# A change to a kernel

A Trainium2 kernel in raw Bass. Each change is traced through the code before it is run; then its result is given, and at the end why.

## The kernel

This version passes the check below. Parts that the changes do not touch are left out, as marked.

~~~python
from contextlib import ExitStack
import concourse.bass as bass
from concourse import mybir
ALU = mybir.AluOpType
ACT = mybir.ActivationFunctionType
AX_X = mybir.AxisListType.X
F32 = mybir.dt.float32
F32R = mybir.dt.float32r
U32 = mybir.dt.uint32
I32 = mybir.dt.int32
P = 128
BANK = 512
QUAD = 32
QUADS = P // QUAD
# ... lines 15 to 19 left out
HI, LO = 0, 1
# ... lines 21 to 30 left out
    def cut(self, *shape):
        n = 1
        for d in shape:
            n *= d
        piece = self.tensor[:, self.at:self.at + n]
        self.at += n
        assert self.at <= self.width, (self.at, self.width)
        if len(shape) == 1:
            return piece
        names = "abcd"[:len(shape)]
        return piece.rearrange(f"p ({' '.join(names)}) -> p {' '.join(names)}",
                               **dict(zip(names, shape)))
def build(nc, x, attn_w, Wq, Wk, Wv, Wo, out_w, mlp_w, Wgate, Wup, Wdown, w_gate, w_up, w_down, out):
# ... lines 44 to 46 left out
    KD = D // P
# ... lines 48 to 54 left out
    CH = BANK // P
    TB = CH * P
    HALVES = tokens // TB
    BLOCKS = batches * HALVES
    STEPS = HALVES * H
    assert HALVES == 2 and H == 8 and CH == 4 and KD == 2 and FT == 2 * CH
# ... lines 61 to 65 left out
    assert KD == HALVES
    x_blocks = x.rearrange("b (s c p) d -> (b s) p c d", p=P, c=CH)
    out_blocks = out.rearrange("b (s c p) d -> (b s) p c d", p=P, c=CH)
    kept = nc.dram_tensor("kept", (BLOCKS, P, CH, ROW), F32).ap()
# ... lines 70 to 75 stand in the diff
    kept_w4 = [nc.dram_tensor(f"kept_w4_{m}", (P, PIECE4[m]), F32).ap() for m in range(len(PIECE_OF))]
    ctx = ExitStack()
    with ctx:
        def sb(name, shape, dt):
            return ctx.enter_context(nc.sbuf_tensor(name, shape, dt))
        def sem(name):
            return ctx.enter_context(nc.semaphore(name))
# ... lines 83 to 96 left out
        hT = r_h[:, :].rearrange("p (s a k t) -> p s a k t", s=2, a=2, k=KD)
# ... lines 98 to 105 left out
        ident = sb("ident", [P, P], F32)
        causal = sb("causal", [P, 1, P], F32)
        nw_attn = sb("nw_attn", [P, KD], F32)
        nw_mlp = sb("nw_mlp", [P, KD], F32)
# ... lines 110 to 116 stand in the diff
        v_sb = one.cut(2, CH, BANK)
        xn = one.cut(2, CH, D)
        h_sb = one.cut(CH, D)
        qT_at = one.at
        qT = one.cut(2, TB)
        factors = qT[:, 1, :].rearrange("p (c n) -> p c n", c=CH)
        kT = one.cut(TB)
        not_yet = one.at
        k_tok = one.cut(CH, P)
        attn = one.cut(CH, P)
        oT = one.cut(CH, P)
# ... lines 128 to 130 left out
        x2 = one.cut(CH, ROW)
        x2_end = one.at
        state = one.cut(CH - 1, P)
        carry = one.cut(H, P)
        assert one.at - not_yet >= 2 * WCOLS
        v_at = CH * D
        raw_w = [work[:, at:at + WCOLS].rearrange("p (k n) -> p k n", k=KD)
                 for at in (v_at + WCOLS, v_at, not_yet)]
        stats = one.cut(CH, 6)
# ... lines 140 to 146 stand in the diff
        down4_at = one.at
        w4_tile = one.cut(max(PIECE4))
        w4_scale = one.cut(3, max(PIECE4) // FP4_GROUP)
        grid_x = x_in.rearrange("p c d -> p (c d)")
        h_flat = h_sb.rearrange("p c d -> p (c d)")
        assert one.at - down4_at >= N4P and max(PIECE4) <= CH * D
        assert one.at - out_at >= WCOLS
        raw_out = work[:, out_at:out_at + WCOLS].rearrange("p (h n) -> p h n", h=H)
        leaving = one.cut(QUADS, 2, CH * QUAD)
        arriving = r_gate4[:, 0:2 * TB].bitcast(F32).rearrange("p (a i x) -> p a i x", a=QUADS, i=2)
# ... lines 157 to 161 left out
        def landed(tile, k):
            return tile.rearrange("p (b k c t) -> p k c b t", b=QUADS, k=KD, c=CH)[:, k]
        def turned4_sb(tile):
            return tile.rearrange("p a (f t) -> p f a t", t=QUAD)
        def as_tokens(row):
            return row.rearrange("p (c b t) -> p c b t", c=CH, b=QUADS)
        def in_quads(tile):
            return tile.rearrange("p (a x) -> p a x", a=QUADS)
# ... lines 170 to 204 left out
        ps = ctx.enter_context(nc.psum_tensor("ps", [P, 8, BANK], F32))
        s_const = sem("s_const")
        def split_product(pe, out_ap, weight, activation, kinds, first, last, skip=False):
            for n, (wp, ap) in enumerate(PRODUCTS):
# ... lines 209 to 211 left out
                done = pe.matmul(out_ap, a, b, start=first and n == 0, stop=last and n == 2,
                                 skip_group_check=skip)
# ... lines 214 to 220 stand in the diff
        DVE_CENTRES = 1
        FIRST_V_BANKS = (B_O, B_STATE, B_TURN, B_Y)
# ... lines 223 to 229 left out
        gu_loaded, gu_hi, gu_ready = sem("wgate_up_loaded"), sem("wgate_up_hi"), sem("wgate_up_ready")
# ... lines 231 to 233 left out
        x_loaded, xn_ready = sem("x_loaded"), sem("xn_ready")
        first_x = [sem(f"first_x_chunk{c}_loaded") for c in range(CH)]
        centred_by_dve, centred_by_act, diagonal = sem("first_x_centred_by_dve"), sem("first_x_centred_by_act"), sem("factor_diagonal")
        minus_mean = sem("minus_mean_ready")
# ... lines 238 to 243 stand in the diff
        k_perm_ready, k_tok_ready = sem("k_perm_ready"), sem("k_tok_ready")
        leaving_clear, moved_out, moved_in = sem("leaving_clear"), sem("moved_out"), sem("moved_in")
        oT_ready, k_turned = sem("oT_ready"), sem("k_turned")
        scores_done, attn_ready = sem("scores_done"), sem("attn_ready")
# ... lines 248 to 260 left out
            return sum(updates(i) for i in range(j))
        UPDATES = updates_before(STEPS)
# ... lines 263 to 269 stand in the diff
        QUANTIZE = 9
        PIECES = len(PIECE_OF)
# ... lines 272 to 303 left out
        def banks4(n, c, e):
            if n == 0 and c == 0:
                return ((B_GATE, B_SCORE), (B_GATE4, B_UP4))[e]
            return B_GATE4, UP4_BANKS[e]
        with nc.Block() as block:
            @block.sync
            def _(sp):
                for c in range(CH):
                    sp.dma_start(x_in[:, c, :], x_blocks[0][:, c, :]).then_inc(first_x[c], 16)
                def load_weight(i):
                    n, c0, c1 = w_parts[i]
                    w = projections[n][0].rearrange("(k p) n -> p k n", p=P)
# ... lines 316 to 322 stand in the diff
                    else:
                        sp.wait_ge(moved_in, 16 * QUADS * (value - 1))
                        sp.wait_ge(k_perm_ready, value)
                    if o is not None:
                        sp.wait_ge(o_norm_ready, o)
# ... lines 328 to 333 stand in the diff
                        sp.wait_ge(oT_ready, turned_o)
                    sp.wait_ge(moved_out, 16 * value)
# ... lines 336 to 348 stand in the diff
                        sp.wait_ge(gu_ready, n + 1)
                        if n:
                            sp.wait_ge(xq_stored, 16 * n)
                        else:
                            sp.wait_ge(h_turned, KD)
# ... lines 354 to 359 left out
                    if h == CH and 3 <= n <= PIECES:
                        sp.wait_ge(piece_ready, n)
                        sp.dma_start(kept_w4[n - 1], h_flat[:, 0:PIECE4[n - 1]]).then_inc(piece_stored, 16)
                    if h == (CH if n == BLOCKS - 1 else H - 1):
                        if n + 2 < BLOCKS:
                            sp.wait_ge(x_rounded, n + 1)
                            sp.dma_start(x_in, x_blocks[n + 2]).then_inc(x_loaded, 16)
                        sp.wait_ge(xq_ready, n + 1)
                        sp.dma_start(kept_xq[n].rearrange("a p x -> p a x"), in_quads(h_flat)).then_inc(xq_stored, 16)
# ... lines 369 to 393 left out
                def load_piece(m, quads):
                    i, k = PIECE_OF[m]
                    for a in quads:
# ... lines 397 to 405 left out
                        for f in range(T4 // 2):
# ... lines 407 to 409 left out
                            sp.dma_start(rows[:, f], w[:, :, at:at + QUAD]).then_inc(piece_loaded, 16)
                def load_turned(to, quads, done_sem):
                    for q in range(QUADS):
                        sp.dma_start(in_quads(to)[q * QUAD:(q + 1) * QUAD],
                                     quads[q].rearrange("(b p) x -> p b x", b=QUADS)).then_inc(done_sem, 16)
                exchange(1, again=False)
                sp.wait_ge(xn_ready, 1)
                sp.dma_start(x_in, x_blocks[1]).then_inc(x_loaded, 16)
# ... lines 418 to 434 left out
                def exchange4(m):
# ... lines 436 to 444 left out
                    for q in range(QUADS):
                        sp.dma_start(landing[q * QUAD:(q + 1) * QUAD],
                                     through[q].rearrange("(b p) x -> p b x", b=QUADS)).then_inc(hq_loaded, 16)
# ... lines 448 to 486 left out
            def _(pool):
                pool.memset(ident[:, :], 0.0).then_inc(s_const, 1)
# ... lines 489 to 500 left out
                for n in range(BLOCKS - 1):
                    pool.wait_ge(sum_read, n + 2)
                    for c in range(CH):
                        pool.wait_ge(g4_ready, n * CH + c + 2)
                        pool.tensor_tensor(res[:, c, :], res[:, c, :], g4[:, c, :], ALU.mult).then_inc(product_ready, 1)
# ... lines 506 to 508 left out
                        done = pool.tensor_tensor(res[:, c, :], res[:, c, :], xb[:, c, :], ALU.add)
# ... lines 510 to 520 stand in the diff
                                             lambda a: hT[:, parity, a, k, :], "weight stationary",
                                             k == 0, k == KD - 1)
                    done.then_inc(done_sem, 1)
                def values(half, c, parity, bank=B_V):
                    for k in range(KD):
                        done = split_product(pe, ps[:, bank, :], lambda a: wv[:, a, k, half * BANK:(half + 1) * BANK],
                                             lambda a: hT[:, parity, a, k, c * P:(c + 1) * P],
                                             "activation stationary", k == 0, k == KD - 1)
                    done.then_inc(v_done, 1)
# ... lines 530 to 548 left out
                for k in range(KD):
# ... lines 550 to 555 left out
                    done.then_inc(h_turned, 1)
                pe.wait_ge(w_ready, 1)
                for k in range(KD):
                    pe.wait_ge(hT_hi, k + 1)
# ... lines 560 to 562 left out
                for k in range(KD):
                    pe.wait_ge(hT_ready, k + 1)
# ... lines 565 to 598 left out
                def score_and_project(b, j, final):
                    t0, n0 = b * STEPS, b * HALVES
                    h, s = j % H, j // H
                    h_next, s_next = (j + 1) % H, ((j + 1) // H) % HALVES
                    last = j == STEPS - 1
                    ahead = not (final and s == HALVES - 1)
                    pe.wait_ge(k_ready, t0 + j + 1)
                    pe.wait_ge(q_ready, t0 + j + 1)
                    if final and last:
# ... lines 608 to 615 stand in the diff
                    done.then_inc(scores_done, 1)
                    if final and last:
                        pe.wait_ge(w4_ready, 2 * KD)
                        gate_up4(0, 0, (0,), (0,))
                    else:
                        pe.wait_ge(k_perm_ready, t0 + j + 1)
                        if (b, j) == (0, 0):
                            pe.wait_ge(w_ready, 4)
                        project(wk, B_K, h_next, s_next, k_done)
                        if (b, j) == (0, 0):
                            pe.wait_ge(w_ready, 5)
                        project(wq, B_Q, h_next, s_next, q_done)
# ... lines 628 to 634 stand in the diff
                    h, s = j % H, j // H
                    ahead = not (final and s == HALVES - 1)
# ... lines 637 to 639 left out
                        pe.wait_ge(state_ready, b * UPDATES + updates_before(j))
                    for c in range(updates(j)):
# ... lines 642 to 654 stand in the diff
                        pe.wait_ge(o_norm_by_act, min(t0 + j, (batches - 1) * STEPS + PLAIN))
                    for c in range(CH):
# ... lines 657 to 665 left out
                    if not first or j >= LAG:
                        if (j - LAG) % H == 0:
                            pe.wait_ge(x2_summed, n0 + s + 1)
# ... lines 669 to 674 stand in the diff
                    score_and_project(0, j, False)
                    attend(0, j, True, False)
# ... lines 677 to 756 left out
                pe.wait_ge(attn_ready, batches * STEPS)
# ... lines 758 to 763 left out
                pe.wait_ge(gu_ready, BLOCKS + 1)
# ... lines 765 to 790 left out
            @block.scalar
# ... lines 792 to 807 stand in the diff
                def copy_q(value, slot):
                    act.wait_ge(q_done, value)
                    act.activation(qT[:, slot, :], ps[:, B_Q, :], ACT.Copy).then_inc(q_ready, 1)
                def copy_k(value):
                    act.wait_ge(k_done, value)
                    act.activation(kT, ps[:, B_K, :], ACT.Copy).then_inc(k_ready, 1)
                def permute_k(value):
                    act.wait_ge(k_done, value)
                    act.activation(k_perm,
                                   ps[:, B_K, :].rearrange("p (c b t) -> p c b t", b=QUADS, t=QUAD), ACT.Copy)\
                       .then_inc(k_perm_ready, 1)
                def copy_v(value, half, c, bank=B_V):
                    act.wait_ge(v_done, value)
                    act.activation(v_sb[:, half, c, :], ps[:, bank, :], ACT.Copy).then_inc(v_ready, 1)
                def o_hi(value):
                    act.wait_ge(oT_ready, value)
                    act.activation(onT[:, HI, :], oT.rearrange("p c n -> p (c n)"), ACT.Copy).then_inc(onT_hi, 1)
                def last_o_hi(value):
                    act.wait_ge(o_turned, value)
                    act.activation(onT[:, HI, :], ps[:, B_TURN, :], ACT.Copy).then_inc(onT_hi, 1)
# ... lines 828 to 845 left out
                def first_state(value, before):
# ... lines 847 to 850 left out
                    act.activation(state[:, 0, :], ps[:, B_STATE, 0:P], ACT.Copy).then_inc(state_ready, 1)
                def x2_squares(value):
                    act.wait_ge(x2_summed, value)
                    for c in range(CH):
                        done = act.activation(squares16[:, c, :], x2[:, c, 0:D], ACT.Square,
                                              accum_out=small[:, XS, c:c + 1])
                    done.then_inc(x2_sq_ready, 1)
                def x2_root(value):
                    act.wait_ge(x2_sq_ready, value)
                    act.activation(small[:, XR, :], small[:, XS, :], ACT.Sqrt, scale=1.0 / D, bias=eps[:, 0:1])\
                       .then_inc(x2_root_ready, 1)
# ... lines 862 to 868 stand in the diff
                        act.wait_ge(w4_ready, PIECES)
                    for c in range(CH):
                        done = act.activation(to[:, c * D:(c + 1) * D], x2[:, c, 0:D], ACT.Copy, scale=x2[:, c, D:D + 1])
                    done.then_inc(h2_ready, 1)
                def xT_hi_of(n, turns):
                    for r in turns:
# ... lines 875 to 877 left out
                        if k == 0:
                            act.wait_ge(loaded, 16 * QUADS * (n + 1))
# ... lines 880 to 885 left out
                def weights4_hi(m, turned_piece):
# ... lines 887 to 890 left out
                    act.activation(to, turned_piece, ACT.Copy).then_inc(w4_hi, 1)
                def weight_hi(i):
                    n, c0, c1 = w_parts[i]
                    act.wait_ge(w_loaded[i], 16)
                    act.activation(projections[n][1][:, HI, :, c0:c1], raw_w[n][:, :, c0:c1], ACT.Copy).then_inc(w_hi, 1)
# ... lines 896 to 900 left out
                def wgate_up_hi(b, s):
                    act.wait_ge(gu_loaded, 32 * (b * HALVES + s) + 32)
                    act.activation(r_gate_up[:, HI, :, s, b * PIECE:(b + 1) * PIECE], gu_piece, ACT.Copy,
                                   scale=nw_mlp[:, s:s + 1])\
                       .then_inc(gu_hi, 1)
                for j, nw in enumerate((attn_w, mlp_w)):
                    act.dma_start((nw_attn, nw_mlp)[j][:, :], nw.rearrange("(k p) -> p k", p=P),
# ... lines 908 to 913 left out
                for c in range(DVE_CENTRES, CH):
                    done = act.activation(h_sb[:, c, :], x_in[:, c, :], ACT.Identity, bias=small[:, XS, c:c + 1])
                    done.then_inc(centred_by_act, 1)
# ... lines 917 to 924 stand in the diff
                weight_hi(3)
# ... lines 926 to 928 left out
                copy_v(1, 0, 0, FIRST_V_BANKS[0])
                weight_hi(5)
                for c in range(1, CH):
                    copy_v(c + 1, 0, c, FIRST_V_BANKS[c])
                def attention(b, j, first, final):
                    t0, n0 = b * STEPS, b * HALVES
                    h, s = j % H, j // H
                    last = j == STEPS - 1
                    ahead = not (final and s == HALVES - 1)
                    if final and last:
                        act.wait_ge(k_turned, 1)
                        act.wait_ge(ds_done, t0 + j)
                        act.activation(k_tok, chunks(ps[:, B_K, :]), ACT.Copy).then_inc(k_tok_ready, 1)
                        last_o_hi(1)
                    else:
                        if not (final and j == STEPS - LAG):
# ... lines 945 to 947 left out
                        if final and j == STEPS - LAG:
                            xT_hi_of(0, range(KD))
# ... lines 950 to 956 stand in the diff
                    if s == 0:
                        first_state(t0 + j + 1, b * UPDATES + updates_before(j))
                    if first and j in (1, 2):
                        weight_out_hi(j - 1)
                    if h == 1:
                        wgate_up_hi(b, s)
# ... lines 963 to 971 stand in the diff
                        normed_h2(n0 + s + 1, grid_x)
                    if final and j == STEPS - LAG:
# ... lines 974 to 978 left out
                    if final and last:
# ... lines 980 to 983 left out
                        last_o_hi(LAG)
# ... lines 985 to 994 stand in the diff
                    for j in range(ROLL, STEPS):
# ... lines 996 to 1007 left out
                def hmT_hi(n, f):
                    act.wait_ge(hm_ready, n * FT + f + 1)
                    act.activation(hmT[:, f % 2, HI, :], hm, ACT.Copy).then_inc(hm_hi, 1)
                def hq(m):
                    act.wait_ge(hq_loaded, 16 * QUADS * (m + 1))
# ... lines 1013 to 1036 left out
                def wdown_hi_of(i):
# ... lines 1038 to 1040 left out
                    act.activation(wdown[:, HI, part, :], raw_wdown[:, part, :], ACT.Copy).then_inc(wdown_hi, 1)
# ... lines 1042 to 1081 left out
            def _(dve):
                def settled(ins, mine):
                    ins.then_inc(dve1, 1)
                    dve.wait_ge(dve1, mine.next())
# ... lines 1086 to 1093 left out
                def ln_stats(parity, n, mine):
# ... lines 1095 to 1107 left out
                    dve.tensor_scalar(ln[:, LNA, 1, :], var, 1.0 + EPS, EPS * EPS, ALU.mult, ALU.add)\
                       .then_inc(ln_arg_ready, 1)
                def ln_roots(parity, n, mine):
                    dve.wait_ge(ln_root_ready, n + 1)
                    y, u = ln[:, LNY, :, :], ln[:, LNU, :, :]
                    settled(dve.reciprocal(y, ln[:, LNR, :, :]), mine)
                    settled(dve.tensor_tensor(u, y, y, ALU.mult), mine)
                    settled(dve.scalar_tensor_tensor(u, u, -0.5, ln[:, LNA, :, :], ALU.mult, ALU.mult), mine)
                    settled(dve.scalar_tensor_tensor(ln_factor[:, parity, :, :], u, 1.5, y, ALU.add, ALU.mult), mine)
                def rms_factor(parity, mine):
# ... lines 1118 to 1133 stand in the diff
                                      ALU.subtract).then_inc(onT_ready, 1)
                def last_o_lo(value):
                    dve.wait_ge(onT_hi, value)
                    dve.tensor_tensor(onT[:, LO, :], ps[:, B_TURN, :], onT[:, HI, :].bitcast(F32), ALU.subtract)\
                       .then_inc(onT_ready, 1)
                def residual(parity, value):
                    dve.wait_ge(y_done, value)
                    dve.wait_ge(x2_stored, value * 16)
                    dve.tensor_tensor(x2[:, :, 0:D], ps[:, B_Y:B_Y + 2, :].rearrange("p a (c d) -> p (a c) d", d=D),
                                      xn[:, parity, :, :], ALU.add).then_inc(x2_summed, 1)
# ... lines 1144 to 1148 left out
                def weight_lo(i):
# ... lines 1150 to 1152 left out
                    dve.tensor_tensor(lo, raw_w[n][:, :, c0:c1], hi.bitcast(F32), ALU.subtract).then_inc(w_ready, 1)
                def weight_out_lo(i):
                    dve.wait_ge(w_hi, W_OUT + i + 1)
                    heads = slice(i * CH, (i + 1) * CH)
                    dve.scalar_tensor_tensor(wo[:, LO, heads, :], raw_out[:, heads, :], nw_out[:, 0:1],
                                             wo[:, HI, heads, :].bitcast(F32), ALU.mult, ALU.subtract).then_inc(w_ready, 1)
                def wgate_up_lo(b, s):
                    dve.wait_ge(gu_hi, b * HALVES + s + 1)
                    hi, lo = (r_gate_up[:, part, :, s, b * PIECE:(b + 1) * PIECE] for part in (HI, LO))
                    dve.scalar_tensor_tensor(lo, gu_piece, nw_mlp[:, s:s + 1], hi.bitcast(F32),
                                             ALU.mult, ALU.subtract).then_inc(gu_ready, 1)
# ... lines 1164 to 1183 left out
                def turn_blocks(to, data, done_sem):
                    for k in range(KD):
                        done = dve.transpose(turned(to, k), by_quads(data, k))
                    done.then_inc(done_sem, 1)
                before = Tally(0)
                ln_stats(0, 0, before)
                dve.tensor_scalar(small[:, XS, :], mv[:, 0, :, 0], -1.0, None, ALU.mult).then_inc(minus_mean, 1)
                dve.sem_inc(gu_ready, 1)
                for c in range(DVE_CENTRES):
                    done = dve.tensor_scalar(h_sb[:, c, :], x_in[:, c, :], mv[:, 0, c, 0:1], None, ALU.subtract)
# ... lines 1194 to 1196 left out
                for c in range(CH):
                    dve.tensor_scalar(factors[:, c, :], ident[:, :], ln_factor[:, 0, 1, c:c + 1], None, ALU.mult)\
                       .then_inc(diagonal, 1)
# ... lines 1200 to 1207 stand in the diff
                    dve.wait_ge(moved_in, 16 * QUADS * value)
                    dve.transpose(k_tok.rearrange("p c (a d) -> p c a d", a=QUADS), k_landed).then_inc(k_tok_ready, 1)
                def early_extras(b, j, mine):
                    h, s = j % H, j // H
                    n = b * HALVES + s
                    ahead, rounds_piece, final = n < BLOCKS - 1, 1 <= n <= PIECES, n == BLOCKS - 1
                    x_of_block = xn[:, s, :, :].rearrange("p c d -> p (c d)")
                    if rounds_piece:
                        piece, scale, grid_w = w4_of(n - 1)
                    if h == 0 and rounds_piece:
                        dve.wait_ge(xq_ready, n)
                        fp4_grid(piece, grid_w, mine)
                    if h == 2 and n:
# ... lines 1221 to 1227 stand in the diff
                        fp4_max(x_of_block, x_scale, mine)
                    if h == CH + 1:
                        if rounds_piece and n <= KD:
                            weights4_lo(n - 1, h_flat[:, 0:N4])
# ... lines 1232 to 1241 left out
                def turn_xq(n):
                    dve.wait_ge(x_rounded, n + 1)
                    dve.wait_ge(gu_ready, n + 2)
                    turn_blocks(h_flat, xq_new, xq_ready)
                def turn_h2(n):
                    dve.wait_ge(h2_ready, n + 1)
                    dve.wait_ge(gu_ready, n + 2)
                    turn_blocks(h_flat, grid_x, h2_turned)
                def late_extras(b, j, mine):
                    h, s = j % H, j // H
                    n = b * HALVES + s
                    ahead, rounds_piece, final = n < BLOCKS - 1, 1 <= n <= PIECES, n == BLOCKS - 1
                    x_of_block = xn[:, s, :, :].rearrange("p c d -> p (c d)")
                    if rounds_piece:
                        piece, scale, grid_w = w4_of(n - 1)
# ... lines 1257 to 1265 left out
                        wgate_up_lo(b, s)
                    if h == 1 and rounds_piece:
# ... lines 1268 to 1276 stand in the diff
                        if not final:
                            dve.wait_ge(h2_turned, n + 1)
# ... lines 1279 to 1281 left out
                    if h == (CH - 1 if final else CH + 2):
                        fp4_add(xq_new, grid_x, mine, ALU.subtract)
# ... lines 1284 to 1293 left out
                    if h == CH + 3 and n < PIECES:
                        piece, scale, grid_w = w4_of(n)
# ... lines 1296 to 1298 left out
                def weights4_lo(m, turned_piece):
# ... lines 1300 to 1304 left out
                    if m < PIECES - 1:
                        dve.tensor_tensor(lo, turned_piece, hi.bitcast(F32), ALU.subtract).then_inc(w4_ready, 1)
# ... lines 1307 to 1314 left out
                    dve.tensor_tensor(hi[high, last, :], turned_piece[high, last, :], hi[high, last, :].bitcast(F32),
                                      ALU.subtract).then_inc(w4_ready, 1)
                def turn_o():
                    dve.transpose(oT.rearrange("p c (a d) -> p c a d", a=QUADS), o_landed).then_inc(oT_ready, 1)
# ... lines 1319 to 1321 left out
                def attention(b, j, first, final, mine):
                    t0, n0 = b * STEPS, b * HALVES
                    h, s = j % H, j // H
                    n = n0 + s
                    ahead = not (final and s == HALVES - 1)
                    dve.wait_ge(scores_done, t0 + j + 1)
                    dve.copy_predicated(attn, causal[:, :, :].bitcast(I32).to_broadcast([P, CH, P]),
                                        ps[:, B_SCORE, :].rearrange("p (c n) -> p c n", c=CH)).then_inc(attn_ready, 1)
# ... lines 1330 to 1335 stand in the diff
                        turn_k(t0 + j + 1)
                        if not first or j >= LAG:
# ... lines 1338 to 1341 left out
                    elif not first or j >= LAG:
# ... lines 1343 to 1361 left out
                    if final and j >= PLAIN:
# ... lines 1363 to 1366 left out
                        dve.tensor_tensor(o_plain, ps[:, B_O, :].rearrange("p (c n) -> p c n", c=CH),
                                          factor.rearrange("p (c n) -> p c n", n=1).to_broadcast([P, CH, P]),
                                          ALU.mult).then_inc(o_norm_ready, 1)
                    else:
                        dve.wait_ge(moved_out, 16 * (t0 + j + 2))
                        dve.tensor_tensor(o_perm[:, 0:SHARE, :, :],
                                          ps[:, B_O, 0:SHARE * P].rearrange("p (c a d) -> p c a d", c=SHARE, a=QUADS),
                                          factor[:, 0:SHARE].rearrange("p (c a d) -> p c a d", a=1, d=1)
                                          .to_broadcast([P, SHARE, QUADS, QUAD]), ALU.mult).then_inc(o_norm_ready, 1)
# ... lines 1376 to 1412 left out
                def quantize_done(c, m, mine):
                    data, again = h4[:, c % 2, 0:N4], h4[:, c % 2, N4:N4P]
                    settled2(dve.tensor_tensor(groups_of(data), groups_of(data), wide(scale4[:, 1, :]), ALU.mult), mine)
                    if m == LAST4:
                        dve.tensor_copy(again, data[:, N4 - REST4:N4]).then_inc(h4_quantized, 1)
# ... lines 1418 to 1424 left out
                    dve.transpose(to[:, FULL4].rearrange("p (d a) t -> p d a t", d=2),
                                  rest.to_broadcast([P, 2, QUADS // 2, QUAD])).then_inc(h4_quantized, 1)
                SCALE_STEPS, ROUND_STEPS = 5, 5
                def mlp_product(n, f):
                    dve.wait_ge(up_done, n * FT + f + 1)
                    dve.wait_ge(s_gate_ready, n * FT + f + 1)
                    dve.tensor_tensor(hm, ps[:, B_UP, :], s_gate, ALU.mult).then_inc(hm_ready, 1)
# ... lines 1432 to 1435 left out
                def product4(n, c, e):
# ... lines 1437 to 1439 left out
                    dve.tensor_tensor(h4[:, c % 2, e * HALF4:(e + 1) * HALF4], ps[:, banks4(n, c, e)[1], 0:HALF4],
                                      s_gate4[:, e, :], ALU.mult).then_inc(h4_ready, 1)
                def hq_lo(m):
                    dve.wait_ge(hq_hi, m + 1)
                    landing, to = hq_homes(m)
                    dve.tensor_tensor(to[:, LO, :, :].rearrange("p f (a t) -> p f a t", t=QUAD), turned4_sb(landing),
                                      to[:, HI, :, :].rearrange("p f (a t) -> p f a t", t=QUAD).bitcast(F32),
                                      ALU.subtract).then_inc(hqT_ready, 1)
                def last_hq_lo():
                    for i, (bank, f0, f1) in enumerate(((B_TURN4, 0, FIRST4), (B_OUT4, FIRST4, T4))):
                        dve.wait_ge(hq_hi, LAST4 + i + 1)
                        dve.tensor_tensor(hqT[:, LO, f0:f1, :],
                                          ps[:, bank, 0:(f1 - f0) * P].rearrange("p (f n) -> p f n", n=P),
                                          hqT[:, HI, f0:f1, :].bitcast(F32), ALU.subtract).then_inc(hqT_ready, 1)
# ... lines 1454 to 1460 left out
                def wdown_lo(i):
                    dve.wait_ge(wdown_hi, i + 1)
                    part = slice(i * FT // 2, (i + 1) * FT // 2)
                    dve.tensor_tensor(wdown[:, LO, part, :], raw_wdown[:, part, :], wdown[:, HI, part, :].bitcast(F32),
                                      ALU.subtract).then_inc(wdown_ready, 1)
# ... lines 1466 to 1555 left out
~~~

## The check

Each version is built for the chip and then run in the instruction-level simulator with its race detector on. The run must end, and the outputs must be finite and agree with the reference within bounds. A version can fail by a data race, a semaphore race, a deadlock, NaN or inf, wrong values, a read of memory that it has not written, or a refusal by the build. The simulator fills memory that was never written with NaN and refuses most reads of bytes that still belong to an earlier tile.

## Change 1, to the kernel above

~~~diff
--- before.py
+++ after.py
@@ -70,6 +70,7 @@
     moved = nc.dram_tensor("moved", (QUADS, P, 2 * CH * QUAD), F32).ap()
     kept_xq, kept_h2 = (nc.dram_tensor(name, (BLOCKS, QUADS, P, KD * CH * QUAD), F32).ap()
                         for name in ("kept_xq", "kept_h2"))
+    kept_h = nc.dram_tensor("kept_h", (HALVES, QUADS, P, KD * CH * QUAD), F32).ap()
     kept_h4 = nc.dram_tensor("kept_h4", (2, QUADS, P, T4 * QUAD), F32).ap()
     PIECE_OF = ((1, 0), (1, 1), (0, 0), (0, 1), (2, 0), (2, 1))
     PIECE4 = (N4, N4, N4, N4, T4 // 2 * D, T4 // 2 * D)
@@ -110,7 +111,7 @@
         nw_out = sb("nw_out", [P, 1], F32)
         eps = sb("eps", [P, 1], F32)
         warm = sb("warm", [P, 1], F32)
-        WORK = 17500
+        WORK = 17508
         work = sb("work", [P, WORK], F32)
         one = Arena(work, WORK)
         x_in = one.cut(CH, D)
@@ -140,7 +141,7 @@
         mv = one.cut(2, CH, 2)
         ln = one.cut(4, 2, CH)
         ln_factor = one.cut(2, 2, CH)
-        small = one.cut(12, CH)
+        small = one.cut(14, CH)
         out_at = one.at
         xq_new = one.cut(CH * D)
         x_scale = one.cut(3, CH * GX)
@@ -214,7 +215,7 @@
             return done
         B_Q, B_K, B_V, B_SCORE, B_STATE, B_O, B_Y = 0, 1, 2, 3, 4, 5, 6
         B_TURN = B_V
-        H_BANKS, FIRST_H_BANKS = (B_K, B_SCORE), (B_STATE, B_SCORE)
+        FIRST_H_BANKS = (B_STATE, B_SCORE)
         LAG, ROLL = 2, 3
         PLAIN = STEPS - LAG - 1
         WARM = 4
@@ -238,6 +239,8 @@
         ln_arg_ready, ln_root_ready = sem("ln_arg_ready"), sem("ln_root_ready")
         h_ready, h_turned = sem("h_ready"), sem("h_turned")
         hT_hi, hT_ready = sem("hT_hi"), sem("hT_ready")
+        h_stored, h_loaded = sem("h_stored"), sem("h_loaded")
+        h_factor_ready = sem("h_factor_ready")
         q_done, q_ready = sem("q_done"), sem("q_ready")
         k_done, k_ready = sem("k_done"), sem("k_ready")
         v_done, v_ready = sem("v_done"), sem("v_ready")
@@ -263,7 +266,7 @@
         LNA, LNR, LNY, LNU = 0, 1, 2, 3
         OA, OR, OS, RO = 2, 3, 4, 5
         XA, XR, XS = 6, 7, 8
-        HR = 9
+        HR, HG, HB = 9, 12, 13
         TMP, YY = 10, 11
         NEWTON = 4
         SHARE = CH // 2
@@ -316,7 +319,7 @@
                     sp.dma_start(raw_w[n][:, :, c0:c1], w[:, :, c0:c1]).then_inc(w_loaded[i], 16)
                 for i in range(W_OUT):
                     load_weight(i)
-                def exchange(value, o=None, turned_o=None, again=True):
+                def exchange(value, o=None, turned_o=None, again=True, next_h=None):
                     if not again:
                         sp.wait_ge(leaving_clear, 1)
                         sp.wait_ge(k_perm_ready, 1)
@@ -328,6 +331,10 @@
                         sp.wait_ge(o_norm_by_act, o)
                     sp.dma_start(moved.rearrange("b p x -> p b x"), leaving.rearrange("p b i x -> p b (i x)"))\
                       .then_inc(moved_out, 16)
+                    if next_h is not None:
+                        sp.wait_ge(h_turned, KD + next_h)
+                        sp.dma_start(kept_h[next_h % HALVES].rearrange("a p x -> p a x"),
+                                     in_quads(x_in.rearrange("p c d -> p (c d)"))).then_inc(h_stored, 16)
                     if again:
                         sp.wait_ge(k_tok_ready, value - 1)
                     if turned_o is not None:
@@ -336,13 +343,17 @@
                     for q in range(QUADS):
                         sp.dma_start(arriving[q * QUAD:(q + 1) * QUAD].rearrange("p a i x -> p a (i x)"),
                                      moved[q].rearrange("(a p) x -> p a x", a=QUADS)).then_inc(moved_in, 16)
+                    if next_h is not None:
+                        sp.wait_ge(h_stored, 16 * next_h)
+                        load_turned(h_flat, kept_h[next_h % HALVES], h_loaded)
                 def attention_transfers(b, j, first, final):
                     t0, n0 = b * STEPS, b * HALVES
                     h, s = j % H, j // H
                     n = n0 + s
                     if not (final and j >= STEPS - LAG):
                         exchange(t0 + j + 2, t0 + j if not first or j else None,
-                                 t0 + j - 1 if not first or j >= LAG else None)
+                                 t0 + j - 1 if not first or j >= LAG else None,
+                                 next_h=n + 1 if h == CH - 1 and n + 1 < BLOCKS else None)
                     if (b, j) == (0, 0):
                         sp.dma_start(raw_out, Wo.rearrange("(h p) n -> p h n", p=P)).then_inc(w_loaded[W_OUT], 16)
                     if h == 0:
@@ -510,11 +521,6 @@
                     done.then_inc(res_ready, 1)
             @block.tensor
             def _(pe):
-                def turn_h(k):
-                    for c in range(CH):
-                        done = pe.transpose(ps[:, H_BANKS[k], c * P:(c + 1) * P], h_sb[:, c, k * P:(k + 1) * P],
-                                            ident[:, :])
-                    done.then_inc(h_turned, 1)
                 def project(w, bank, h, parity, done_sem):
                     for k in range(KD):
                         done = split_product(pe, ps[:, bank, :], lambda a: w[:, a, k, h * P:(h + 1) * P],
@@ -608,8 +614,6 @@
                         for c in range(CH):
                             done = pe.transpose(ps[:, B_K, c * P:(c + 1) * P], kT[:, c * P:(c + 1) * P], ident[:, :])
                         done.then_inc(k_turned, 1)
-                    if h == CH and ahead:
-                        pe.wait_ge(hT_ready, (n0 + s) * KD + 2 * KD)
                     for c in range(CH):
                         done = pe.matmul(ps[:, B_SCORE, c * P:(c + 1) * P], kT[:, c * P:(c + 1) * P],
                                          qT[:, j % 2, c * P:(c + 1) * P], start=True, stop=True)
@@ -628,7 +632,7 @@
                         if (b, j) == (0, 0):
                             pe.wait_ge(w_ready, W_OUT)
                     pe.wait_ge(v_ready, min(CH, STEPS - j) + t0 + j if final else t0 + j + CH)
-                    if ahead or h < CH:
+                    if (ahead or h < CH) and h != CH:
                         values(*((1, h, s) if h < CH else (0, h - CH, 1 - s)))
                 def attend(b, j, first, final):
                     t0, n0 = b * STEPS, b * HALVES
@@ -642,13 +646,6 @@
                         done = pe.matmul(ps[:, B_STATE, c * P:(c + 1) * P], k_tok[:, c, :],
                                          v_sb[:, half, c, hv:hv + P], start=True, stop=True)
                     done.then_inc(ds_done, 1)
-                    if h == CH - 1 and ahead:
-                        pe.wait_ge(h_ready, n0 + s + 1)
-                        pe.wait_ge(k_perm_ready, t0 + j + 2)
-                        pe.wait_ge(k_ready, t0 + j + 2)
-                        turn_h(0)
-                        pe.wait_ge(attn_ready, t0 + j + 1)
-                        turn_h(1)
                     pe.wait_ge(attn_ready, t0 + j + 1)
                     if not first or j:
                         pe.wait_ge(o_norm_ready, t0 + j)
@@ -669,6 +666,9 @@
                         if first and j - LAG in (0, CH):
                             pe.wait_ge(w_ready, W_OUT + 1 + (j - LAG) // CH)
                         out_projection((j - LAG) % H, t0 + j - 1)
+                    if h == CH and ahead:
+                        pe.wait_ge(hT_ready, (n0 + s) * KD + 2 * KD)
+                        values(0, 0, 1 - s)
                     if final and j > PLAIN:
                         turn_o(t0 + j)
                 for j in range(ROLL):
@@ -792,16 +792,22 @@
             def _(act):
                 def chunks(t):
                     return t.rearrange("p (c n) -> p c n", c=CH)
-                def normed_h(parity, value):
-                    act.wait_ge(xn_ready, value)
-                    act.wait_ge(gu_ready, value)
-                    for c in range(CH):
-                        done = act.activation(h_sb[:, c, :], xn[:, parity, c, :], ACT.Copy, scale=small[:, HR, c:c + 1])
+                def normed_h(n):
+                    act.wait_ge(h_factor_ready, n)
+                    act.wait_ge(gu_ready, n + 1)
+                    for c in range(CH):
+                        done = act.activation(h_sb[:, c, :], x_in[:, c, :], ACT.Identity, bias=small[:, HB, c:c + 1],
+                                              scale=small[:, HG, c:c + 1])
                     done.then_inc(h_ready, 1)
-                def turned_hi(k, parity, value, banks=H_BANKS):
-                    act.wait_ge(h_turned, value)
-                    act.activation(hT[:, parity, HI, k, :], ps[:, banks[k], :], ACT.Copy,
+                def first_turned_hi(k):
+                    act.wait_ge(h_turned, k + 1)
+                    act.activation(hT[:, 0, HI, k, :], ps[:, FIRST_H_BANKS[k], :], ACT.Copy,
                                    scale=nw_attn[:, k:k + 1]).then_inc(hT_hi, 1)
+                def turned_hi(parity, n):
+                    act.wait_ge(h_loaded, 16 * QUADS * n)
+                    for k in range(KD):
+                        act.activation(as_tokens(hT[:, parity, HI, k, :]), landed(h_flat, k), ACT.Copy,
+                                       scale=nw_attn[:, k:k + 1]).then_inc(hT_hi, 1)
                 def ln_sqrt(value):
                     act.wait_ge(ln_arg_ready, value)
                     act.activation(ln[:, LNR, :, :], ln[:, LNA, :, :], ACT.Sqrt).then_inc(ln_root_ready, 1)
@@ -862,7 +868,7 @@
                 def normed_h2(value, to):
                     act.wait_ge(x2_ready, value)
                     if value <= BLOCKS:
-                        act.wait_ge(xn_ready, min(value + 1, BLOCKS))
+                        act.wait_ge(h_stored, 16 * min(value, BLOCKS - 1))
                         if value == BLOCKS:
                             act.wait_ge(x_rounded, BLOCKS)
                     else:
@@ -917,8 +923,8 @@
                 weight_hi(0)
                 weight_hi(1)
                 act.wait_ge(s_nw, 48)
-                turned_hi(0, 0, 1, FIRST_H_BANKS)
-                turned_hi(1, 0, 2, FIRST_H_BANKS)
+                first_turned_hi(0)
+                first_turned_hi(1)
                 weight_hi(2)
                 permute_k(1)
                 copy_k(1)
@@ -950,7 +956,7 @@
                         if not first or j >= LAG:
                             o_hi(t0 + j - 1)
                         copy_q(t0 + j + 2, (j + 1) % 2)
-                    if ahead or h < CH:
+                    if (ahead or h < CH) and h != CH:
                         if (b, j) == (0, 0):
                             act.wait_ge(w_ready, 5)
                         copy_v(t0 + j + CH + 1, *((1, h) if h < CH else (0, h - CH)))
@@ -963,9 +969,8 @@
                     if h == 2:
                         x2_squares(n0 + s + 1)
                         x2_root(n0 + s + 1)
-                    if h == CH - 1 and ahead:
-                        turned_hi(0, 1 - s, (n0 + s) * KD + KD + 1)
-                        turned_hi(1, 1 - s, (n0 + s) * KD + KD + 2)
+                    if h == CH and ahead:
+                        turned_hi(1 - s, n0 + s + 1)
                     if h == CH and n0 + s in (1, 2):
                         weights4_hi(n0 + s - 1, h_flat[:, 0:N4])
                     if h == CH:
@@ -985,10 +990,12 @@
                     o_root(t0 + j + 1)
                     if not (final and j >= PLAIN):
                         o_norm_share(t0 + j + 1)
+                    if h == CH and ahead:
+                        copy_v(t0 + j + CH + 1, 0, 0)
                     if h == 0 and ahead:
                         ln_sqrt(n0 + s + 2)
-                    if h == 2 and ahead:
-                        normed_h(1 - s, n0 + s + 2)
+                    if h == 1 and ahead:
+                        normed_h(n0 + s + 1)
                 for j in range(ROLL):
                     attention(0, j, True, False)
                 for b in range(batches - 1):
@@ -1118,16 +1125,29 @@
                     u = ln[:, LNU, 0, :]
                     settled(dve.tensor_tensor(u, ln_factor[:, parity, 0, :], ln_factor[:, parity, 1, :], ALU.mult), mine)
                     settled(dve.tensor_tensor(small[:, HR, :], u, ln[:, LNA, 0, :], ALU.mult), mine)
+                def h_factors(parity, mine):
+                    settled(dve.tensor_tensor(small[:, HG, :], small[:, HR, :], ln_factor[:, parity, 0, :], ALU.mult), mine)
+                    dve.scalar_tensor_tensor(small[:, HB, :], mv[:, parity, :, 0], -1.0, small[:, HG, :],
+                                             ALU.mult, ALU.mult).then_inc(h_factor_ready, 1)
                 def normalize(parity):
                     for c in range(CH):
                         done = dve.tensor_scalar(xn[:, parity, c, :], x_in[:, c, :], mv[:, parity, c, 0:1],
                                                  ln_factor[:, parity, 0, c:c + 1], ALU.subtract, ALU.mult)
                     done.then_inc(xn_ready, 1)
-                def turned_lo(k, parity, value, banks=H_BANKS):
-                    dve.wait_ge(hT_hi, value)
-                    dve.scalar_tensor_tensor(hT[:, parity, LO, k, :], ps[:, banks[k], :], nw_attn[:, k:k + 1],
-                                             hT[:, parity, HI, k, :].bitcast(F32), ALU.mult, ALU.subtract)\
+                def first_turned_lo(k):
+                    dve.wait_ge(hT_hi, k + 1)
+                    dve.scalar_tensor_tensor(hT[:, 0, LO, k, :], ps[:, FIRST_H_BANKS[k], :], nw_attn[:, k:k + 1],
+                                             hT[:, 0, HI, k, :].bitcast(F32), ALU.mult, ALU.subtract)\
                        .then_inc(hT_ready, 1)
+                def turned_lo(parity, n):
+                    for k in range(KD):
+                        dve.wait_ge(hT_hi, n * KD + k + 1)
+                        for c in range(CH):
+                            done = dve.scalar_tensor_tensor(as_tokens(hT[:, parity, LO, k, :])[:, c],
+                                                            landed(h_flat, k)[:, c], nw_attn[:, k:k + 1],
+                                                            as_tokens(hT[:, parity, HI, k, :])[:, c].bitcast(F32),
+                                                            ALU.mult, ALU.subtract)
+                        done.then_inc(hT_ready, 1)
                 def o_lo(value):
                     dve.wait_ge(onT_hi, value)
                     dve.tensor_tensor(onT[:, LO, :], oT.rearrange("p c n -> p (c n)"), onT[:, HI, :].bitcast(F32),
@@ -1200,8 +1220,8 @@
                 weight_lo(0)
                 weight_lo(1)
                 dve.wait_ge(s_nw, 48)
-                turned_lo(0, 0, 1, FIRST_H_BANKS)
-                turned_lo(1, 0, 2, FIRST_H_BANKS)
+                first_turned_lo(0)
+                first_turned_lo(1)
                 weight_lo(2)
                 normalize(0)
                 def turn_k(value):
@@ -1221,7 +1241,10 @@
                         residual(1 - s, n)
                     if h == 3 and rounds_piece:
                         fp4_add(piece, grid_w, mine, ALU.subtract)
+                    if h == CH and ahead:
+                        turned_lo(1 - s, n + 1)
                     if h == CH and rounds_piece:
+                        dve.wait_ge(hT_ready, (n + 2) * KD)
                         dve.transpose(h_flat[:, 0:PIECE4[n - 1]].rearrange("p (b t) -> p b t", t=QUAD),
                                       piece.rearrange("p (b t) -> p b t", t=QUAD)).then_inc(piece_ready, 1)
                     if h == (0 if final else CH):
@@ -1268,9 +1291,9 @@
                         fp4_add(piece, grid_w, mine)
                     if h == 2 and ahead:
                         normalize(1 - s)
-                    if h == CH - 1 and ahead:
-                        turned_lo(0, 1 - s, n * KD + KD + 1)
-                        turned_lo(1, 1 - s, n * KD + KD + 2)
+                        dve.wait_ge(xn_ready, n + 2)
+                        dve.wait_ge(h_ready, n + 1)
+                        turn_blocks(x_in.rearrange("p c d -> p (c d)"), h_flat, h_turned)
                     if h == CH - 1 and rounds_piece:
                         settled(fp4_scaled(piece, scale), mine)
                     if h == (1 if final else CH + 1):
@@ -1330,6 +1353,7 @@
                     if h == 1 and ahead:
                         ln_roots(1 - s, n + 1, mine)
                         rms_factor(1 - s, mine)
+                        h_factors(1 - s, mine)
                     if h == 3:
                         x2_factor(n + 1, mine)
                     if not (final and j == STEPS - 1):
~~~

### Trace

1. Hunks, in order.
   - DRAM: `kept_h` (2 x 4 x 128 x 256).
   - `WORK` 17500 to 17508; `small` 12 to 14 rows.
   - `H_BANKS` goes.
   - Semaphores `h_stored`, `h_loaded`, `h_factor_ready`; rows `HG, HB = 12, 13`.
   - SP: `exchange` gains `next_h`: store `x_in` to `kept_h`, wait, load `h_flat`. It is used at h == 3.
   - PE: `turn_h` and its waits go. The `hT_ready` wait and `values(0, 0, 1 - s)` of h == 4 move to the end of `attend`.
   - ACT: `normed_h` reads `x_in` and moves from h == 2 to h == 1. `turned_hi` reads `h_flat` at h == 4. `normed_h2` waits on `h_stored`. The `copy_v` of h == 4 moves later.
   - DVE: `h_factors`, a `turn_blocks` into `x_in` at h == 2, `turned_lo` at h == 4, and a wait before the piece transpose.

2. Space and shapes. Two rows of CH = 4 make 8 floats, exactly the growth of `WORK`, 32 bytes per partition. `x_in` flat is 1024 columns; `in_quads` gives 4 x 256, and KD*CH*QUAD = 256. Both DMA sides are 128 x 4 x 256. `load_turned` reads `kept_h[.][q]` as 32 x 4 x 256, the shape of its destination quadrant. `load_turned` is defined after `exchange`, but the only earlier call, `exchange(1, again=False)`, comes after its definition and passes no `next_h`. Shapes close.

3. Arithmetic. The old h was `xn * HR` with xn = (x - mean) * r. Now HG = HR * r and HB = -mean * HG, so Identity gives x*HG + HB, the same value. HR is `settled`, HG is `settled`, and then HB reads HG, so the Vector engine's same-engine read-after-write hazard, which the Trainium skill says needs a semaphore, is covered. HB's increment also follows HG, so ACT sees both. A rewrite of HG in the next block follows the DVE's wait on `h_ready` at h == 2.

4. `normed_h` at h == 1. For block n it waits `h_factor_ready` >= n+1 and `gu_ready` >= n+2. The old call passed n+2 to `gu_ready` too. `gu_ready` starts at 1 by `dve.sem_inc` and gains one per `wgate_up_lo`, so block n's weight piece is fully read first. Could the earlier position deadlock? `h_factors` runs in the DVE's own h == 1 step. The condition over `wgate_up_lo(b, s)` is left out. It sits just before `if h == 1 and rounds_piece`, and ACT's `wgate_up_hi` is at h == 1. If it is the h == 1 late step, what it needs from ACT (`wgate_up_hi`) is issued before `normed_h`. No cycle is visible in the printed lines.

5. `x_in` contents. At h == 1 it holds block n+1, ordered through `ln_stats` to `h_factor_ready`. At h == 2 `normalize` reads it, then the DVE waits `xn_ready` >= n+2 (1 from `normalize(0)`, plus n+1) and `h_ready` >= n+1. Only then does `turn_blocks` overwrite `x_in`; both readers are finished. Next, `normed_h2(n + 1, grid_x)` writes the same bytes at h == 4 and waits `h_stored` >= 16*(n+1), the store of this very block. For the last block `min` caps it at BLOCKS-1, which is the total. The reload at h == 7 follows on SP, which already waited on `h_stored`. Closed.

6. Is `h_turned` a semaphore race, since PE and DVE both increment it? PE makes 2 increments. ACT's `first_turned_hi` waits 1 and 2 before the `hT_hi` that the DVE's `first_turned_lo` waits for, and the DVE increments later at h == 2 in the same queue. So no DVE increment can meet SP's `h_turned, KD` or ACT's 1 and 2. SP's `KD + next_h` is 3 for n = 0 and 2+n+1 in general; it matches.

7. `kept_h` and `h_flat`. Store, wait 16*next_h, then four loads with 64 increments to `h_loaded`; ACT waits 64*(n+1). `h_flat` is overwritten only after `h_turned`, hence after the transposes read it. Reuse of a `kept_h` half two blocks later is ordered: `h_loaded` to `hT_hi` to `turned_lo` to a later `h_turned`, which SP waits on.

8. The layout of `turned_hi`/`turned_lo`. `landed(h_flat, k)` is p c b t, and `as_tokens` gives p c b t on the 512 tokens. ACT takes three free dimensions; the DVE takes one c at a time, two free dimensions [4, 32] on each operand. The token order is c*128 + b*32 + t, the same as the old chunks. ACT fills HI before LO reads it through `hT_hi` >= (n+1)*2 + k + 1; for n = 0 the call is `turned_lo(1, 1)`, so waits are 3 and 4 after the initial 2. Counts agree.

9. The new wait `dve.wait_ge(hT_ready, (n + 2) * KD)` before the piece transpose has no `ahead` test. For n = BLOCKS-1 it would want (BLOCKS+1)*2, while the total is BLOCKS*2. Can that occur? It needs `1 <= n <= PIECES`, with PIECES = 6. ACT waits `w4_ready, PIECES`, and every piece is transposed only in blocks 1 to 6, so BLOCKS is at least 7, and BLOCKS = 2*batches makes it at least 8. Then n = 6 is still ahead. The value of `batches` itself is not printed, but six pieces need blocks 1..6. In those blocks the DVE's own `turned_lo` immediately before supplies the count.

10. The removed PE waits. `B_K` and `B_SCORE` no longer receive h from `turn_h`. The next `project(wk, B_K, ...)` still follows `k_perm_ready` and `k_ready`; scores still follow `attend`'s `attn_ready`. No bank loses its guard.

11. V at h == 4. `v_ready` is awaited in `score_and_project`, so `B_V` is free; nothing printed writes it before the end of `attend` when `ahead`. `values(0, 0, 1 - s)` waits `hT_ready` >= 2n+4. ACT's chain is `turned_hi`, `normed_h2`, `o_root`, `o_norm_share`, then `copy_v(t0 + 9, 0, 0)`. PE's `values` needs only `turned_hi` and `turned_lo`, both earlier than `copy_v`. The next step waits `v_ready` >= t0 + 5 + 4 = t0 + 9: exact. v_sb half 0 is no longer read at h == 4, where half 1 is in use.

12. A cycle through SP at h == 3? Before its wait on `h_turned`, SP has issued `moved_out` for value t0+5, which the DVE's step 3 needs. The DVE's step 2 needs `moved_out` t0+4 and `moved_in` t0+3, both from earlier exchanges. Its late step waits on `normed_h` of ACT's step 1. So `h_turned` arrives. ACT's h == 4 then needs `h_loaded`, which SP issues after `k_tok_ready` t0+4 and `oT_ready`, both from DVE steps no later than 3, where nothing now waits on ACT's step 4. No cycle.

13. Other writers of `h_flat`: the piece transpose follows `hT_ready`; `weights4_hi` follows `turned_hi` on ACT; `turn_h2` and `turn_xq` come later on the DVE, after HI and LO were read. `grid_w` spans h == 0 to 3 for a piece while `x_in` holds the next block, so it cannot already have been `x_in`. Its home is left out.

14. Weighing. No certain fault was found. The riskiest access is the DVE's `turn_blocks` into `x_in`, closed by the `xn_ready` and `h_ready` waits before it and the `h_stored` wait after it. The remaining doubt is the omitted lines around `wgate_up_lo` and the main PE loop. The forecast is a pass.

Verdict before the run: it passes the check (chance of passing: 80 in 100).

### Result

The version passed the check. It also gave the right result on a Trainium2 chip.

## Why change 1 passed

A near version failed with a data race:

~~~text
RaceCondition: Single-core race (core 0)
WRITE(work) without proper synchronization with prior op READ(work) which is DVE instruction #81, but this WRITE is only synchronized with DVE instructions through #78.
Prior Instruction I-11142 : DVE TensorScalarPtr out=[dt.float32@work_set+6144:[[17508, 128], [1, 256]]] in=[dt.float32@work_set:[[17508, 128], [1, 256]], dt.float32@work_set+14244:[[17508, 128], [1, 1]], dt.float32@work_set+14292:[[17508, 128], [1, 1]]] op0=AluOpType.subtract reverse0=False op1=AluOpType.mult reverse1=False apply_transpose=False is_tensor_scalar_addr=False is_scalar_tensor_tensor=False is_tensor_tensor_scan=False negate_second_output=False 
[cut]
~~~

From that version to this one:

~~~diff
--- before.py
+++ after.py
@@ -1245,4 +1245,5 @@
                         turned_lo(1 - s, n + 1)
                     if h == CH and rounds_piece:
+                        dve.wait_ge(hT_ready, (n + 2) * KD)
                         dve.transpose(h_flat[:, 0:PIECE4[n - 1]].rearrange("p (b t) -> p b t", t=QUAD),
                                       piece.rearrange("p (b t) -> p b t", t=QUAD)).then_inc(piece_ready, 1)
@@ -1291,4 +1292,5 @@
                     if h == 2 and ahead:
                         normalize(1 - s)
+                        dve.wait_ge(xn_ready, n + 2)
                         dve.wait_ge(h_ready, n + 1)
                         turn_blocks(x_in.rearrange("p c d -> p (c d)"), h_flat, h_turned)
~~~

The change makes `x_in` a second home for turned h: in the late step at h == 2 the DVE runs `normalize(1 - s)`, which reads `x_in`, and then `turn_blocks(x_in..., h_flat, h_turned)`, which overwrites it. Both are DVE instructions, but queue order alone does not order the write behind the reads for the race detector. `dve.wait_ge(xn_ready, n + 2)` does: `normalize` increments `xn_ready` on its last chunk, once for block 0 and once per later block, so n + 2 is this block's count. `dve.wait_ge(h_ready, n + 1)` covers the other reader, ACT's `normed_h`, and also the data it wrote into `h_flat`.

The near version had the `h_ready` wait but not the `xn_ready` one. Its message names a DVE read, I-11142, subtract then mult from `work_set` offset 0 into offset 6144 with 256 columns. That is `normalize`: `x_in` is the first cut, and 6144 is 1024 + 4096 + 1024, the start of `xn[:, 1]`, if `v_sb` follows `x_in` directly. The write is synchronized only through DVE #78, while the read is #81. The writer is not printed; it is likely the transpose in `turn_blocks`.

The other added line, `dve.wait_ge(hT_ready, (n + 2) * KD)`, similarly orders the piece transpose into `h_flat` after `turned_lo`'s reads. No shown message tests it.

The trace in hindsight. The forecast was right. Step 5 decided it: it names both waits before `turn_blocks` and the readers each one covers, and step 14 ranks that access as the riskiest; the near version's race is exactly there. Step 9 also saw the `hT_ready` wait and counted it correctly, but treated it mainly as a deadlock risk.

One step has a slip: step 13 lists `weights4_hi` among the writers of `h_flat`, but the printed call passes `h_flat[:, 0:N4]` as `turned_piece`, the source that its activation reads. The forecast does not hang on it. Step 4 rested on the left-out condition over `wgate_up_lo`, step 9 on an unprinted `batches`, step 12 on partly printed queues, and step 13 on the unseen home of `grid_w`. The pass settles for this run the doubts about deadlock in steps 4, 9 and 12, and step 14's doubt about the omitted PE loop.

To carry over. When a change makes an engine overwrite a buffer that the same engine has just read, check for a wait that covers that last read, with a count that includes it, or an explicit drain; a wait on another engine's reader does not cover it unless that engine had itself waited for that read.
